# A change to a kernel

A Trainium2 kernel in raw Bass. Each change is traced through the code before it is run; then its result is given, and at the end why.

## The inputs

The reference program's inputs, by name, type and shape:

~~~text
x: float32 [1250, 512]
src: int32 [40000]
dst: int32 [40000]
edge_attr_32: float32 [40000, 32]
edge_attr_4: float32 [40000, 4]
L0_gnn_W_pre0: float32 [128, 128]
L0_gnn_b_pre0: float32 [128]
L0_gnn_W_pre1: float32 [128, 128]
L0_gnn_W_nd0: float32 [128, 128]
L0_gnn_b_nd0: float32 [128]
L0_gnn_W_nd1: float32 [128, 128]
L0_gnn_W_g1: float32 [256, 256]
L0_gnn_b_g1: float32 [256]
L0_gnn_W_g2: float32 [256, 256]
L0_gnn_b_g2: float32 [256]
L0_gnn_W_f1: float32 [32, 32]
L0_gnn_W_f2: float32 [32, 512]
L0_gnn_W_s1: float32 [384, 32]
L0_gnn_W_s2: float32 [32, 512]
L0_gnn_W_o0: float32 [128, 128]
L0_gnn_b_o0: float32 [128]
L0_gnn_W_o1: float32 [128, 128]
L0_ffn_router_w: float32 [8, 512]
L0_ffn_router_b: float32 [8]
L0_ffn_fc1_w: float32 [8, 2048, 512]
L0_ffn_fc1_b: float32 [8, 2048]
L0_ffn_fc2_w: float32 [8, 512, 1024]
L0_ffn_fc2_b: float32 [8, 512]
~~~

## The kernel

This version passes the check below. Parts that the changes do not touch are left out, as marked.

~~~python
import math
from contextlib import ExitStack
import numpy as np
import concourse.bass as bass
from concourse import mybir
F32 = mybir.dt.float32
F32R = mybir.dt.float32r
F16 = mybir.dt.float16
BF16 = mybir.dt.bfloat16
I32 = mybir.dt.int32
ALU = mybir.AluOpType
ACT = mybir.ActivationFunctionType
AXIS = mybir.AxisListType
N, D, E = 1250, 512, 40000
MUL = 128
G = 10
NG = N // G
EP = 125
EC = E // EP
# ... lines 20 to 22 left out
A_ID, B_ID, SH, ATTR = 32, 33, 34, 0
HID = 32
ROW = 3 * MUL + 4 * MUL
# ... lines 26 to 28 left out
NEXP = 8
FF = 1024
EPS = 1e-5
TILE = 256
TILE_BITS = 8
CHUNK = 3 * D + 2
UNITS = (2 * N - NEXP) // 128 + NEXP
SMALLS = NEXP - 1
BIGS = (UNITS - SMALLS) // 2
TILES = BIGS + SMALLS
SLOTS = BIGS * TILE + SMALLS * 128
ORDER = (0, 1, 10, 2, 11, 3, 12, 4, 5, 13, 6, 14, 7, 15, 8, 9, 16)
def wait(eng, sem, value):
    if isinstance(value, int) and value <= 0:
        return
    eng.wait_ge(sem, value)
def prepare(nc, a, keep, scratch):
    CB = 4
    RB = 8
    LEAD = 3
    BATCHES = EC // CB
    FRONT = 2
    NODE = ((3, 2, 2), (3, 2, 2), (3, 2, 2), (3, 2, 2), (3, 2, 2), (2, 2, 2), (2, 2, 2), (2, 2, 1), (2, 1, 1), (2, 1, 1))
    HALF = EC // 2
    with ExitStack() as ctx:
        def sb(name, shape, dt=F32):
            return ctx.enter_context(nc.sbuf_tensor(name, shape, dt))
        def ps(name, shape, dt=F32):
            return ctx.enter_context(nc.psum_tensor(name, shape, dt))
        def sem(name):
            return ctx.enter_context(nc.semaphore(name))
# ... lines 60 to 63 left out
        rank = sb("rank", [EP, G, EC])
        pos_i = sb("pos_i", [EP, EC], I32)
        part_i = sb("part_i", [EP, 2, EC], I32)
        part = sb("part", [EP, 2, EC])
# ... lines 68 to 70 left out
        iota_slot = sb("iota_slot", [EP, 128], BF16)
        in_tile = [sb(f"in_tile{k}", [EP, TILES_E], BF16) for k in range(RB * CB)]
        in_slot = [sb(f"in_slot{k}", [EP, CB, 128], BF16) for k in range(RB)]
        off_slot = sb("off_slot", [EP, CB, 128], BF16)
        small = sb("small", [EP, 5, G])
        cnt_i = sb("cnt_i", [EP, 2, G], I32)
        step_no = sb("step_no", [1, STEPS])
        step_f = sb("step_f", [1, STEPS])
        tri = sb("tri", [EP, EP])
        onesq = sb("onesq", [EP, EP])
        stats = sb("stats", [NG, G, 6])
        mv = sb("mv", [NG, G, 2])
        std = sb("std", [NG, G])
        std1 = sb("std1", [NG, G])
        rstd = sb("rstd", [NG, G])
# ... lines 86 to 96 left out
        ones_row = sb("ones_row", [1, NG])
# ... lines 98 to 139 left out
        xT_ps = sem("xT_ps")
# ... lines 141 to 214 left out
            def link(ins):
                done[0] += 1
                ins.then_inc(dve_step, 1)
                dve.wait_ge(dve_step, done[0])
# ... lines 219 to 262 left out
                dve.tensor_scalar(keep["acc"][:, t, :], keep["x"][:, t, :], mv[:, t, 0:1], rstd[:, t:t + 1],
                                  ALU.subtract, ALU.mult).then_inc(xn_ready, 1)
# ... lines 265 to 474 left out
def edges(nc, a, keep, scratch):
    U, V, R = 5, 6, 10
    with ExitStack() as ctx:
        def sb(name, shape, dt=F32):
            return ctx.enter_context(nc.sbuf_tensor(name, shape, dt))
        def ps(name, shape, dt=F32):
            return ctx.enter_context(nc.psum_tensor(name, shape, dt))
        def sem(name):
            return ctx.enter_context(nc.semaphore(name))
        rec = [sb(f"rec{k}", [128, 2, 2 * HID]) for k in range(R)]
        oh = [sb(f"oh{k}", [128, 2, NG]) for k in range(R)]
        rows = [sb(f"rows{k}", [128, 2, ROW]) for k in range(V)]
# ... lines 487 to 518 left out
        S = {n: sem(n) for n in names.split()}
# ... lines 520 to 535 left out
            def body(s):
                if exists(s + 5):
                    tables(s + 5)
            iterations(body)
        @block.gpsimd
        def _(pool):
# ... lines 542 to 552 left out
            def gather(s):
                k = s % V
                pool.wait_ge(rec_landed[s % U], 32 * (s // U + 1))
                wait(pool, S["u_ready"], s - V + 1)
                wait(pool, S["term_ready"], 6 * (s - V + 1))
                for t in range(2):
                    pool.indirect_dma_start(
                        out=rows[k][:, t, :], out_offset=None, in_=scratch["rows"],
                        in_offset=bass.IndirectOffsetOnAxis(ap=rec[s % R][:, t, B_ID:B_ID + 1].bitcast(I32), axis=0)
                    ).then_inc(rows_landed[k], 16)
# ... lines 563 to 569 left out
            def body(s):
                vectors(s, 0)
                vectors(s, 1)
                if exists(s + 5):
                    gather(s + 5)
                if exists(s + 9):
                    records(s + 9)
# ... lines 577 to 586 left out
        def _(dve):
# ... lines 588 to 656 left out
            def body(s):
# ... lines 658 to 678 left out
        def _(act):
# ... lines 680 to 694 left out
            def filters(s, t):
# ... lines 696 to 699 left out
                act.activation(fs[:, t, 0:2 * MUL], ps_f[:, 0:2 * MUL], ACT.Copy,
                               scale=rec[c][:, t, SH:SH + 1]).then_inc(S["fs_ready"], 1)
                act.activation(fs[:, t, 2 * MUL:4 * MUL], ps_f[:, 2 * MUL:4 * MUL], ACT.Copy).then_inc(S["fs_ready"], 1)
            def terms(s, t):
# ... lines 704 to 706 left out
                for m in range(3):
                    act.activation(term[s % 2][:, m, t, :], rows[k][:, t, (4 + m) * MUL:(5 + m) * MUL], ACT.Copy,
                                   scale=rec[c][:, t, SH + 1 + m:SH + 2 + m]).then_inc(S["term_ready"], 1)
# ... lines 710 to 719 left out
            def onehots(s):
# ... lines 721 to 724 left out
                for t in range(2):
                    act.activation(off[:, t:t + 1, :], keep["iota"][:, bass.ds(g, 1), :], ACT.Square, scale=-1.0,
                                   bias=rec[c][:, t, A_ID:A_ID + 1]).then_inc(S["off_ready"], 1)
# ... lines 728 to 730 left out
            def body(s):
# ... lines 732 to 750 left out
        def _(pe):
            def transposes(s):
                c = s % R
                pe.wait_ge(rec_landed[s % U], 32 * (s // U + 1))
                pe.wait_ge(S["oh_ready"], s + 1)
                wait(pe, S["recT_ready"], s)
                for t in range(2):
                    pe.transpose(ps_tr[0:NG, 1 + t, :], oh[c][:, t, :], keep["ident"][:, :])
                pe.transpose(ps_tr[0:3 * HID, 0, :], rec[c][:, :, :].rearrange("p t k -> p (t k)")[:, 0:3 * HID],
                             keep["ident"][:, :]).then_inc(S["tr_done"], 1)
# ... lines 761 to 802 left out
            def sums(s, t):
                c = s % R
                if t == 0:
                    wait(pe, S["acc_done"], s)
                    pe.wait_ge(S["w4_ready"], s + 1)
                pe.wait_ge(S["out1_done"], 2 * s + t + 1)
                pe.matmul(ps_sum[:, :], oh[c][:, t, :], feat[:, t, 0:4 * MUL], start=(t == 0), stop=False)
                pe.matmul(ps_sum[:, 0:MUL], oh[c][:, t, :], w4[:, t, :], start=False, stop=(t == 1)
                          ).then_inc(S["tile_summed"], 1)
            def body(s):
# ... lines 813 to 830 left out
            iterations(body)
def ffn(nc, a, keep, scratch, out):
# ... lines 833 to 844 stand in the diff
        def ps(name, shape, dt=F32):
            return ctx.enter_context(nc.psum_tensor(name, shape, dt))
# ... lines 847 to 905 stand in the diff
                             (bo0[:, :], a["L0_gnn_b_o0"].rearrange("(c p) -> c p", c=1)),
# ... lines 907 to 922 stand in the diff
            pool.iota(big_row[:, BIGS:TILES + 1], [[TILE, (SMALLS + 1) // 2], [0, 2]], base=TILE * BIGS,
# ... lines 924 to 941 stand in the diff
            def link(ins):
# ... lines 943 to 994 stand in the diff
            dve.tensor_tensor(gap[:, 0, :], top[:, :, 1], top[:, :, 0], ALU.subtract).then_inc(S["gap_ready"], 1)
            for t in range(G):
# ... lines 997 to 1003 stand in the diff
            link(ins)
            for e in range(NEXP):
                ins = dve.tensor_tensor_scan(rank[:, e, :], hit[:, e, :], zeros[:, :], 0.0, ALU.add, ALU.add)
            link(ins)
# ... lines 1008 to 1017 stand in the diff
            link(dve.tensor_copy(small[:, 1:3, :], cnt_i[:, 1:3, :]))
# ... lines 1019 to 1026 stand in the diff
            dve.tensor_scalar(small[:, 0, :], small[:, 0, :], -1.0, float(SLOTS - 128), ALU.mult, ALU.add)
            link(dve.tensor_tensor(odd[:, :, :], rank[:, :, :], by_expert(8), ALU.is_gt))
            dve.tensor_tensor(odd[:, :, :], odd[:, :, :], by_expert(0), ALU.mult)
            link(dve.tensor_tensor(rank[:, :, :], rank[:, :, :], by_expert(7), ALU.add))
            link(dve.tensor_tensor(rank[:, :, :], rank[:, :, :], odd[:, :, :], ALU.add))
# ... lines 1032 to 1040 stand in the diff
            dve.tensor_tensor(reach[:, :, :], *reached(big_row[:, 0:TILES], 5, TILES))
            dve.tensor_tensor(reach_odd[:, :, :], *reached(odd_row[:, :], 6, SMALLS))
            link(dve.tensor_scalar(by_odd[:, 1, :], odd_row[:, :], small[0:1, 4, NEXP - 1:NEXP], None, ALU.is_lt))
            dve.tensor_reduce(by_pair[:, :], reach[:, :, :], AXIS.X, ALU.add)
            link(dve.tensor_reduce(by_odd[:, 0, :], reach_odd[:, :, :], AXIS.X, ALU.add))
# ... lines 1046 to 1121 stand in the diff
    with ExitStack() as ctx:
        def sb(name, shape, dt=F32):
            return ctx.enter_context(nc.sbuf_tensor(name, shape, dt))
        def ps(name, shape, dt=F32):
# ... lines 1126 to 1135 stand in the diff
        b2_in = [sb(f"b2_in{i}", [2, D]) for i in range(U)]
        b2c = sb("b2c", [2, D], F32R)
        b2 = [sb(f"b2_{i}", [2, D], F32R) for i in range(U)]
# ... lines 1139 to 1141 left out
        ones2 = sb("ones2", [2, 128], F32R)
        gate = sb("gate", [128, 2, TILE])
# ... lines 1144 to 1167 stand in the diff
        @block.sync
# ... lines 1169 to 1201 stand in the diff
                s, f, _ = chunk(s, f)
                if split(s):
                    act.wait_ge(raw_in[f], 16 * s + 16)
                    act.activation(w1[f % 4][:, HI, :], raw[f][:, 0:2 * D], ACT.Copy).then_inc(S["w1_hi"], 1)
            def w2_hi(s, f):
                s, f, _ = chunk(s, f)
                if split(s):
                    act.activation(w2[f][:, HI, :], raw[f][:, 2 * D:3 * D], ACT.Copy).then_inc(S["w2_hi"], 1)
            def tokens(s, k):
                for j in range(SIZE[s]):
                    act.wait_ge(S["xT_ps"], UNIT[s] + j + 1)
                    if LARGE[s]:
                        act.activation(xT[LARGES[s] % U][:, HI, :, j * 128:(j + 1) * 128], ps_x[j][:, :, :], ACT.Copy
                                       ).then_inc(S["xT_hi"], 1)
# ... lines 1216 to 1233 stand in the diff
                    act.wait_ge(S["h_ps"], n + 1)
                    wait(act, S["a_ready"], n - 1)
                    t = 128 * SIZE[s]
                    act.activation(gate[:, f % 2, 0:t], ps_h[f % 4][:, 0, 0:t], ACT.Silu,
                                   bias=raw[f][:, 3 * D:3 * D + 1]).then_inc(S["gate_ready"], 1)
                    w1_hi(s, f + LAG)
                    if LARGE[s]:
                        act.wait_ge(S["a_ready"], n + 1)
                        act.activation(act_a[f % 4][:, HI, :], act_f[:, f % 2, :], ACT.Copy).then_inc(S["a_hi"], 1)
                    if f == LAG - 1 and has(s - 1):
                        results(s - 1)
                    w2_hi(s, f + LAG)
                    if f == 5 and has(s + 1):
                        tokens(s + 1, (k + 1) % U)
            act.wait_ge(S["set3"], 5)
            act.activation(ones2[:, :], ones_f[:, :], ACT.Copy).then_inc(S["ones_ready"], 1)
            tokens(0, 0)
            for f in range(LAG):
                w1_hi(0, f)
                w2_hi(0, f)
# ... lines 1254 to 1260 stand in the diff
            dve.memset(sign[:, :], -1.0).then_inc(S["set3"], 1)
            dve.memset(ones_f[:, :], 1.0).then_inc(S["set3"], 1)
# ... lines 1263 to 1285 left out
            def body(s, k):
                for f in range(FC):
# ... lines 1288 to 1291 left out
                    dve.scalar_tensor_tensor(product, ps_h[f % 4][:, 1, 0:t], raw[f][:, 3 * D + 1:3 * D + 2],
                                             gate[:, f % 2, 0:t], ALU.add, ALU.mult).then_inc(S["a_ready"], 1)
                    if LARGE[s]:
                        dve.wait_ge(S["a_hi"], LARGES[s] * FC + f + 1)
                        dve.tensor_tensor(act_a[f % 4][:, LO, :], act_f[:, f % 2, :],
                                          act_a[f % 4][:, HI, :].bitcast(F32), ALU.subtract).then_inc(S["a_split"], 1)
# ... lines 1298 to 1301 left out
            for f in range(LAG):
# ... lines 1303 to 1320 stand in the diff
                    for c in range(4):
                        ins = pe.transpose(ps_x[j][:, c, :], xs[:, j, c * 128:(c + 1) * 128], keep["ident"][:, :])
                    ins.then_inc(S["xT_ps"], 1)
            def up(s, k, f):
                n = s * FC + f
                if LARGE[s]:
                    pe.wait_ge(S["xT_ready"], 2 * LARGES[s] + 2)
                    pe.wait_ge(S["w1_ready"], LARGES[s] * FC + f + 1)
                else:
                    pe.wait_ge(S["x32_ready"], LITTLE[s] + 1)
                    pe.wait_ge(raw_in[f], 16 * s + 16)
# ... lines 1332 to 1366 left out
            def body(s, k):
                for f in range(FC):
                    up(s, k, f)
                    down(s, f - LAG)
                    if f == 4 and has(s + 1):
                        transposes(s + 1)
# ... lines 1373 to 1381 left out
def program(nc, a, out):
    with ExitStack() as ctx:
# ... lines 1384 to 1391 stand in the diff
        sb("ident", [128, 128])
        sb("half", [128, 1])
        with ExitStack() as gnn:
            ctx_, ctx = ctx, gnn
            sb("iota", [128, G, NG])
# ... lines 1397 to 1404 left out
            ctx = ctx_
        ffn(nc, a, keep, scratch, out)
def kernel(**inputs):
# ... lines 1408 to 1426 left out
    fc = FF // 128
# ... lines 1428 to 1431 left out
    i["b2"] = np.ascontiguousarray(np.stack([i["L0_ffn_fc2_b"]] * 2, axis=1))
# ... lines 1433 to 1438 stand in the diff
~~~

## The check

Each version is built for the chip and then run in the instruction-level simulator with its race detector on. The run must end, and the outputs must be finite and agree with the reference within bounds. A version can fail by a data race, a semaphore race, a deadlock, NaN or inf, wrong values, a read of memory that it has not written, or a refusal by the build. The simulator fills memory that was never written with NaN and refuses most reads of bytes that still belong to an earlier tile.

## Change 1, to the kernel above

~~~diff
--- before.py
+++ after.py
@@ -833,12 +833,17 @@
     with ExitStack() as ctx:
         def sb(name, shape, dt=F32):
             return ctx.enter_context(nc.sbuf_tensor(name, shape, dt))
-        plan = {"weight": sb("weight", [NG, 2, G]),
-                "slot": sb("slot", [NG, 2, G], I32),
-                "tile_expert": sb("tile_expert", [1, TILES], I32)}
-        route(nc, a, keep, scratch, plan)
+        fc = FF // 128
+        plan = {"weight": sb("weight", [128, UNITS]),
+                "token": sb("token", [128, UNITS], I32),
+                "tile_expert": sb("tile_expert", [1, TILES], I32),
+                "raw": [sb(f"raw{i}", [128, CHUNK]) for i in range(fc)],
+                "raw_in": [ctx.enter_context(nc.semaphore(f"raw_in{i}")) for i in range(fc)],
+                "xs": sb("xs_tile", [128, 2, D]),
+                "xs_in": ctx.enter_context(nc.semaphore("xs_in"))}
+        route(nc, a, keep, scratch, plan, out)
         experts(nc, a, keep, scratch, plan, out)
-def route(nc, a, keep, scratch, plan):
+def route(nc, a, keep, scratch, plan, out):
     with ExitStack() as ctx:
         def sb(name, shape, dt=F32):
             return ctx.enter_context(nc.sbuf_tensor(name, shape, dt))
@@ -847,59 +852,64 @@
         wo0 = sb("wo0", [128, MUL])
         wo1 = sb("wo1", [128, MUL])
         bo0 = sb("bo0", [1, MUL])
-        ones_row = sb("ones_row2", [1, NG])
+        ones = sb("ones2r", [128, NG])
         rw = sb("rw_s", [128, 4, NEXP])
         rb = sb("rb_s", [1, NEXP])
         eps_t = sb("eps_t2", [NG, 1])
         tri = sb("tri2", [NG, NG])
-        onesq = sb("onesq2", [NG, NG])
+        zeros = sb("zeros2", [NG, 2 * G])
+        zero_rows = sb("zero_rows", [128, D])
         big_row = sb("big_row", [1, TILES + 1])
         odd_row = sb("odd_row", [1, SMALLS])
+        iota_slot = sb("iota_place", [NG, 128])
+        iota_unit = sb("iota_unit", [NG, UNITS])
+        number = sb("number", [NG, 2, G])
+        spare = sb("spare", [128, 1])
         reach = sb("reach", [1, TILES, NEXP - 1])
         reach_odd = sb("reach_odd", [1, SMALLS, NEXP - 1])
         by_pair = sb("by_pair", [1, TILES])
         by_odd = sb("by_odd", [1, 4, SMALLS])
-        s1 = [sb(f"s1_{k}", [NG, D]) for k in range(2)]
         accT = [sb(f"accT{k}", [128, 4, NG]) for k in range(2)]
-        x3 = sb("x3", [NG, G, D])
+        x2T = [sb(f"x2T{k}", [128, 4, NG]) for k in range(2)]
+        router = sb("router", [NG, 2, NEXP])
         stats = sb("stats2", [NG, G, 6])
         mv = sb("mv2", [NG, G, 2])
-        mean = sb("mean2", [NG, G])
         std = sb("std2", [NG, G])
         rstd = sb("rstd2", [NG, G])
-        x3s = [sb(f"x3s{k}", [NG, D]) for k in range(2)]
-        x3Ts = [sb(f"x3Ts{k}", [128, 4, NG]) for k in range(2)]
+        shift = sb("shift2", [NG, G])
+        offset = sb("offset", [NG, G, NEXP])
         logit = sb("logit", [NG, G, NEXP])
         top = sb("top", [NG, G, 8])
         topi = sb("topi", [NG, G, 8], mybir.dt.uint32)
         choice = sb("choice", [NG, 2, G])
         gap = sb("gap", [NG, 3, G])
+        weight = sb("weight2", [NG, 2, G])
         hit = sb("hit", [NG, NEXP, 2 * G])
         odd = sb("odd", [NG, NEXP, 2 * G])
         rank = sb("rank2", [NG, NEXP, 2 * G])
         small = sb("small2", [NG, 9, NEXP])
-        zeros = sb("zeros2", [NG, 2 * G])
-        zero_slots = sb("zero_slots", [128, 3 * D])
         cnt_i = sb("cnt_i2", [NG, 3, NEXP], I32)
-        pos = sb("pos2", [NG, 2 * G])
+        pos_i = sb("pos_i2", [NG, 2 * G], I32)
+        part_i = sb("part_i2", [NG, 2, 2 * G], I32)
+        part = sb("part2", [NG, 2, 2 * G])
+        in_slot = sb("slot_hot2", [NG, 2 * G, 128])
+        in_unit = sb("unit_hot2", [NG, 2 * G, UNITS])
+        entry = sb("entry", [NG, 2 * G, 2, UNITS])
+        none = sb("none", [128, UNITS])
         ps_T = [ps(f"ps_T{k}", [128, 4, NG]) for k in range(2)]
         ps_o = [ps(f"ps_o{k}", [NG, 4, MUL]) for k in range(2)]
-        ps_l = [ps(f"ps_l{k}", [NG, NEXP]) for k in range(2)]
-        ps_cnt = ps("ps_cnt", [NG, 2, NEXP])
-        names = ("params_in zeros_set2 filled2 set2 tri_set dve2_step s1_ready accT_ps accT_ready o_ps x2_ready var2 std2_done x3s_ready "
-                 "x3_done x3T_ps x3T_ready l_ps l_ready gap_ready exp2_ready totals2 prefixed2 slots_ready sent")
+        ps_X = [ps(f"ps_X{k}", [128, 4, NG]) for k in range(2)]
+        ps_l = ps("ps_l", [NG, G, NEXP])
+        ps_c = ps("ps_c", [128, 4, NEXP])
+        ps_table = ps_T[0][:, :, :].rearrange("p c n -> p (c n)")[:, 0:2 * UNITS].rearrange("p (i u) -> p i u", i=2)
+        names = ("params_in set2 tri_set dve2_step accT_ps accT_ready o_ps x2_ready x2T_ps x2T_ready l_ps router_ps router_set "
+                 "var2 std2_done norm2_ready x3_ready out_set gap_ready exp2_ready totals2 prefixed2 planned slots_hot "
+                 "entries_ready table_ps tokens_ready")
         S = {n: ctx.enter_context(nc.semaphore(n)) for n in names.split()}
         block = ctx.enter_context(nc.Block())
-        def has(t):
-            return not isinstance(t, int) or t < G
-        def groups(eng, body):
-            for t in range(2):
-                body(t, t)
-            with eng.Fori(1, G // 2 - 1) as r:
-                for k in range(2):
-                    body(r * 2 + k, k)
-            for t in range(G - 2, G):
-                body(t, t % 2)
+        CONSTS = 11
+        def token_rows(table, t):
+            return [(slice(0, 112), table[t * NG:t * NG + 112, :]), (slice(112, NG), table[t * NG + 112:(t + 1) * NG, :])]
         @block.sync
         def _(sp):
             for dst, src in ((wo0[:, :], a["L0_gnn_W_o0"]), (wo1[:, :], a["L0_gnn_W_o1"]),
@@ -907,16 +917,27 @@
                              (rw[:, :, :], a["rw"].rearrange("(c p) e -> p c e", p=128)),
                              (rb[:, :], a["L0_ffn_router_b"].rearrange("(c p) -> c p", c=1))):
                 sp.dma_start(dst, src).then_inc(S["params_in"], 16)
-            sp.wait_ge(S["zeros_set2"], 1)
-            slots = scratch["x_slots"].rearrange("(k p f) d -> k p (f d)", p=128, f=3)
-            for i in range(SLOTS // 384):
-                sp.dma_start(slots[i], zero_slots[:, :]).then_inc(S["filled2"], 16)
+            sp.wait_ge(S["set2"], CONSTS)
+            sp.dma_start(scratch["x3"][N:N + 128, :], zero_rows[:, :]).then_inc(S["out_set"], 16)
+            sp.dma_start(out[N:N + 128, :], zero_rows[:, :]).then_inc(S["out_set"], 16)
+            for t in range(G):
+                sp.wait_ge(S["x2_ready"], 2 * t + 2)
+                for p, rows in token_rows(out, t):
+                    sp.dma_start(rows, keep["x"][p, t, :]).then_inc(S["out_set"], 16)
+            for t in range(G):
+                sp.wait_ge(S["x3_ready"], t + 1)
+                for p, rows in token_rows(scratch["x3"], t):
+                    sp.dma_start(rows, keep["acc"][p, t, :]).then_inc(S["out_set"], 16)
+            sp.wait_ge(S["planned"], 1)
+            e = sp.value_load(plan["tile_expert"][0:1, ORDER[0]:ORDER[0] + 1], min_val=0, max_val=NEXP - 1)
+            for f in range(FF // 128):
+                sp.dma_start(plan["raw"][f][:, :], a["wc"][bass.ds(e, 1), f:f + 1].rearrange("e f p w -> p (e f w)")
+                             ).then_inc(plan["raw_in"][f], 16)
         @block.gpsimd
         def _(pool):
-            pool.memset(zero_slots[:, :], 0.0).then_inc(S["zeros_set2"], 1)
-            pool.memset(ones_row[:, :], 1.0).then_inc(S["set2"], 1)
+            pool.memset(zero_rows[:, :], 0.0).then_inc(S["set2"], 1)
+            pool.memset(ones[:, :], 1.0).then_inc(S["set2"], 1)
             pool.memset(eps_t[:, :], EPS).then_inc(S["set2"], 1)
-            pool.memset(onesq[:, :], 1.0).then_inc(S["set2"], 1)
             pool.memset(zeros[:, :], 0.0).then_inc(S["set2"], 1)
             pool.iota(big_row[:, 0:BIGS], [[TILE, BIGS]], base=0, channel_multiplier=0,
                       allow_small_or_imprecise_dtypes=True).then_inc(S["set2"], 1)
@@ -924,18 +945,23 @@
                       channel_multiplier=0, allow_small_or_imprecise_dtypes=True).then_inc(S["set2"], 1)
             pool.iota(odd_row[:, :], [[-128, SMALLS]], base=128 * (SMALLS - 1), channel_multiplier=0,
                       allow_small_or_imprecise_dtypes=True).then_inc(S["set2"], 1)
-            pool.wait_ge(S["set2"], 7)
-            pool.affine_select(out=tri[:, :], in_=onesq[:, :], compare_op=ALU.is_ge,
+            pool.iota(iota_slot[:, :], [[1, 128]], base=0, channel_multiplier=0,
+                      allow_small_or_imprecise_dtypes=True).then_inc(S["set2"], 1)
+            pool.iota(iota_unit[:, :], [[1, UNITS]], base=0, channel_multiplier=0,
+                      allow_small_or_imprecise_dtypes=True).then_inc(S["set2"], 1)
+            pool.iota(number[:, :, :].rearrange("p i g -> p (i g)"), [[0, 2], [NG, G]], base=1, channel_multiplier=1,
+                      allow_small_or_imprecise_dtypes=True).then_inc(S["set2"], 1)
+            pool.iota(spare[:, :], [[0, 1]], base=N + 1, channel_multiplier=1,
+                      allow_small_or_imprecise_dtypes=True).then_inc(S["set2"], 1)
+            pool.wait_ge(S["set2"], CONSTS)
+            pool.affine_select(out=tri[:, :], in_=ones[0:NG, :], compare_op=ALU.is_ge,
                                fill=0.0, base=-1, pattern=[[1, NG]], channel_multiplier=-1).then_inc(S["tri_set"], 1)
-            pool.wait_ge(S["filled2"], 16 * (SLOTS // 384))
-            pool.wait_ge(S["x3_done"], G)
-            pool.wait_ge(S["slots_ready"], 1)
-            for i in range(2):
-                for t in range(G):
-                    pool.indirect_dma_start(
-                        out=scratch["x_slots"], out_offset=bass.IndirectOffsetOnAxis(ap=plan["slot"][:, i, t:t + 1], axis=0),
-                        in_=x3[:, t, :], in_offset=None).then_inc(S["sent"], 16)
-            pool.wait_ge(S["sent"], 16 * 2 * G)
+            pool.wait_ge(S["out_set"], 16 * (2 + 4 * G))
+            pool.wait_ge(S["tokens_ready"], 1)
+            for j in range(2):
+                pool.indirect_dma_start(
+                    out=plan["xs"][:, j, :], out_offset=None, in_=scratch["x3"],
+                    in_offset=bass.IndirectOffsetOnAxis(ap=plan["token"][:, j:j + 1], axis=0)).then_inc(plan["xs_in"], 16)
         @block.vector
         def _(dve):
             done = [0]
@@ -943,52 +969,32 @@
                 done[0] += 1
                 ins.then_inc(S["dve2_step"], 1)
                 dve.wait_ge(S["dve2_step"], done[0])
-            def sums(t, k):
-                wait(dve, S["accT_ps"], t - 1)
-                dve.tensor_scalar(s1[k][:, :].unsqueeze(1), keep["acc"][:, bass.ds(t, 1), :], 1.0, None, ALU.mult
-                                  ).then_inc(S["s1_ready"], 1)
-            def linear(t, k):
-                wait(dve, S["x2_ready"], 2 * t)
-                if has(t + 2):
-                    sums(t + 2, k)
-                if not isinstance(t, int) or t > 0:
-                    dve.bn_stats(stats[:, bass.ds(t - 1, 1), :].rearrange("p g s -> p (g s)"),
-                                 keep["x"][:, bass.ds(t - 1, 1), :].rearrange("p g d -> p (g d)"))
-                x_t = keep["x"][:, bass.ds(t, 1), :]
+            def statistics(t):
+                dve.wait_ge(S["x2_ready"], 2 * t + 2)
+                return dve.bn_stats(stats[:, t, :], keep["x"][:, t, :])
+            for t in range(G):
+                x_t = keep["x"][:, t, :]
                 dve.wait_ge(S["o_ps"], t + 1)
-                dve.tensor_tensor(x_t[:, :, 0:MUL], ps_o[k][:, 0:1, :], x_t[:, :, 0:MUL], ALU.add).then_inc(S["x2_ready"], 1)
-                x_v = x_t[:, :, MUL:D].rearrange("p g (u m) -> p (g m) u", m=3)
-                dve.tensor_tensor(x_v, ps_o[k][:, 1:4, :], x_v, ALU.add).then_inc(S["x2_ready"], 1)
-            sums(0, 0)
-            sums(1, 1)
-            groups(dve, linear)
-            dve.wait_ge(S["x2_ready"], 2 * G)
-            link(dve.bn_stats(stats[:, G - 1, :], keep["x"][:, G - 1, :]))
+                dve.tensor_tensor(x_t[:, MUL:D].rearrange("p (u m) -> p m u", m=3), ps_o[t % 2][:, 1:4, :],
+                                  x_t[:, MUL:D].rearrange("p (u m) -> p m u", m=3), ALU.add).then_inc(S["x2_ready"], 1)
+                dve.tensor_tensor(x_t[:, 0:MUL], ps_o[t % 2][:, 0, :], x_t[:, 0:MUL], ALU.add).then_inc(S["x2_ready"], 1)
+                if t > 0:
+                    statistics(t - 1)
+            link(statistics(G - 1))
             for t in range(G):
                 ins = dve.bn_aggr(mv[:, t, :], stats[:, t, :])
             ins.then_inc(S["var2"], 1)
             dve.wait_ge(S["var2"], 1)
-            link(dve.tensor_copy(mean[:, :], mv[:, :, 0]))
+            dve.wait_ge(S["router_set"], 1)
+            link(dve.tensor_tensor(offset[:, :, :], mv[:, :, 0:1].to_broadcast([NG, G, NEXP]),
+                                   router[:, 0:1, :].to_broadcast([NG, G, NEXP]), ALU.mult))
+            dve.wait_ge(S["l_ps"], G)
+            dve.tensor_tensor(logit[:, :, :], ps_l[:, :, :], offset[:, :, :], ALU.subtract)
             dve.wait_ge(S["std2_done"], 1)
             link(dve.reciprocal(rstd[:, :], std[:, :]))
-            def normed(t, k):
-                wait(dve, S["x3T_ps"], t - 1)
-                wait(dve, S["x3_done"], t - 1)
-                dve.tensor_scalar(x3s[k][:, :].unsqueeze(1), keep["x"][:, bass.ds(t, 1), :], mean[:, bass.ds(t, 1)],
-                                  rstd[:, bass.ds(t, 1)], ALU.subtract, ALU.mult).then_inc(S["x3s_ready"], 1)
-            def router(t, k):
-                dve.wait_ge(S["x3s_ready"], t + 1)
-                dve.tensor_scalar(x3[:, bass.ds(t, 1), :], x3s[k][:, :].unsqueeze(1), 1.0, None, ALU.mult
-                                  ).then_inc(S["x3_done"], 1)
-                if has(t + 2):
-                    normed(t + 2, k)
-                dve.wait_ge(S["l_ps"], t + 1)
-                dve.tensor_scalar(logit[:, bass.ds(t, 1), :], ps_l[k][:, :].unsqueeze(1), 1.0, None, ALU.mult
-                                  ).then_inc(S["l_ready"], 1)
-            normed(0, 0)
-            normed(1, 1)
-            groups(dve, router)
-            dve.wait_ge(S["l_ready"], G)
+            dve.scalar_tensor_tensor(shift[:, :], mv[:, :, 0], -1.0, rstd[:, :], ALU.mult, ALU.mult).then_inc(S["norm2_ready"], 1)
+            link(dve.tensor_tensor(logit[:, :, :], logit[:, :, :], rstd[:, :].unsqueeze(2).to_broadcast([NG, G, NEXP]), ALU.mult))
+            link(dve.tensor_tensor(logit[:, :, :], logit[:, :, :], router[:, 1:2, :].to_broadcast([NG, G, NEXP]), ALU.add))
             for t in range(G):
                 ins = dve.max(top[:, t, :], logit[:, t, :])
             link(ins)
@@ -997,7 +1003,7 @@
                 ins = dve.max_index(topi[:, t, :], top[:, t, :], logit[:, t, :])
             link(ins)
             link(dve.tensor_copy(choice[:, :, :], topi[:, :, 0:2].rearrange("p g i -> p i g")))
-            dve.wait_ge(S["set2"], 7)
+            dve.wait_ge(S["set2"], CONSTS)
             chosen = choice[:, :, :].rearrange("p i g -> p (i g)")
             for e in range(NEXP):
                 ins = dve.tensor_scalar(hit[:, e, :], chosen, float(e), None, ALU.is_equal)
@@ -1008,10 +1014,10 @@
             dve.tensor_copy(small[:, 0, :], rank[:, :, 2 * G - 1]).then_inc(S["totals2"], 1)
             dve.wait_ge(S["exp2_ready"], 1)
             link(dve.tensor_scalar(gap[:, 2, :], gap[:, 1, :], 1.0, None, ALU.add))
-            link(dve.reciprocal(plan["weight"][:, 0, :], gap[:, 2, :]))
-            link(dve.tensor_tensor(plan["weight"][:, 1, :], gap[:, 1, :], plan["weight"][:, 0, :], ALU.mult))
+            link(dve.reciprocal(weight[:, 0, :], gap[:, 2, :]))
+            link(dve.tensor_tensor(weight[:, 1, :], gap[:, 1, :], weight[:, 0, :], ALU.mult))
             dve.wait_ge(S["prefixed2"], 1)
-            link(dve.tensor_scalar(cnt_i[:, 0, :], ps_cnt[:, 1, :], 127.0, None, ALU.add))
+            link(dve.tensor_scalar(cnt_i[:, 0, :], ps_c[0:NG, 3, :], 127.0, None, ALU.add))
             dve.tensor_scalar(cnt_i[:, 1, :], cnt_i[:, 0, :], TILE_BITS, TILE_BITS,
                               ALU.logical_shift_right, ALU.logical_shift_left)
             link(dve.tensor_scalar(cnt_i[:, 2, :], cnt_i[:, 0, :], 128, None, ALU.bitwise_and))
@@ -1019,8 +1025,8 @@
             dve.tensor_tensor_scan(small[:, 3, :], small[:, 1, :], zeros[:, 0:NEXP], 0.0, ALU.add, ALU.add)
             link(dve.tensor_tensor_scan(small[:, 4, :], small[:, 2, :], zeros[:, 0:NEXP], 0.0, ALU.add, ALU.add))
             link(dve.tensor_tensor(small[:, 5:7, :], small[:, 3:5, :], small[:, 1:3, :], ALU.subtract))
-            dve.scalar_tensor_tensor(small[:, 7, :], ps_cnt[:, 0, :], -1.0, small[:, 5, :], ALU.add, ALU.add)
-            dve.scalar_tensor_tensor(small[:, 8, :], ps_cnt[:, 0, :], -1.0, small[:, 1, :], ALU.mult, ALU.add)
+            dve.scalar_tensor_tensor(small[:, 7, :], ps_c[0:NG, 2, :], -1.0, small[:, 5, :], ALU.add, ALU.add)
+            dve.scalar_tensor_tensor(small[:, 8, :], ps_c[0:NG, 2, :], -1.0, small[:, 1, :], ALU.mult, ALU.add)
             link(dve.tensor_tensor(small[:, 0, :], small[:, 3, :], small[:, 6, :], ALU.add))
             def by_expert(k):
                 return small[:, k, :].unsqueeze(2).to_broadcast([NG, NEXP, 2 * G])
@@ -1032,9 +1038,22 @@
             link(dve.tensor_tensor(rank[:, :, :], rank[:, :, :], hit[:, :, :], ALU.mult))
             link(dve.tensor_tensor(rank[:, 0:4, :], rank[:, 0:4, :], rank[:, 4:8, :], ALU.add))
             link(dve.tensor_tensor(rank[:, 0:2, :], rank[:, 0:2, :], rank[:, 2:4, :], ALU.add))
-            link(dve.tensor_tensor(pos[:, :], rank[:, 0, :], rank[:, 1, :], ALU.add))
-            dve.tensor_copy(plan["slot"][:, :, :], pos[:, :].rearrange("p (i g) -> p i g", i=2)
-                            ).then_inc(S["slots_ready"], 1)
+            link(dve.tensor_tensor(pos_i[:, :], rank[:, 0, :], rank[:, 1, :], ALU.add))
+            dve.tensor_scalar(part_i[:, 0, :], pos_i[:, :], 127, None, ALU.bitwise_and)
+            link(dve.tensor_scalar(part_i[:, 1, :], pos_i[:, :], 7, None, ALU.logical_shift_right))
+            link(dve.tensor_copy(part[:, :, :], part_i[:, :, :]))
+            def slots(first):
+                return dve.tensor_tensor(in_slot[:, first:first + G, :],
+                                         iota_slot[:, :].unsqueeze(1).to_broadcast([NG, G, 128]),
+                                         part[:, 0, first:first + G].unsqueeze(2).to_broadcast([NG, G, 128]), ALU.is_equal)
+            def spread(values):
+                return values.rearrange("p i g -> p (i g)").unsqueeze(2).to_broadcast([NG, 2 * G, UNITS])
+            link(dve.tensor_tensor(in_unit[:, :, :], iota_unit[:, :].unsqueeze(1).to_broadcast([NG, 2 * G, UNITS]),
+                                   part[:, 1, :].unsqueeze(2).to_broadcast([NG, 2 * G, UNITS]), ALU.is_equal))
+            dve.tensor_tensor(entry[:, :, 0, :], in_unit[:, :, :], spread(number[:, :, :]), ALU.mult)
+            dve.tensor_tensor(entry[:, :, 1, :], in_unit[:, :, :], spread(weight[:, :, :]), ALU.mult).then_inc(S["entries_ready"], 1)
+            slots(0).then_inc(S["slots_hot"], 1)
+            slots(G).then_inc(S["slots_hot"], 1)
             def reached(rows, k, n):
                 return (rows.unsqueeze(2).to_broadcast([1, n, NEXP - 1]),
                         small[0:1, k, 1:NEXP].unsqueeze(1).to_broadcast([1, n, NEXP - 1]), ALU.is_ge)
@@ -1046,76 +1065,107 @@
             link(dve.tensor_tensor(by_odd[:, 2, :], by_odd[:, 0, :], by_pair[:, BIGS:TILES], ALU.subtract))
             link(dve.tensor_tensor(by_odd[:, 3, :], by_odd[:, 2, :], by_odd[:, 1, :], ALU.mult))
             link(dve.tensor_tensor(by_pair[:, BIGS:TILES], by_pair[:, BIGS:TILES], by_odd[:, 3, :], ALU.add))
-            link(dve.tensor_copy(plan["tile_expert"][:, :], by_pair[:, :]))
+            dve.tensor_copy(plan["tile_expert"][:, :], by_pair[:, :]).then_inc(S["planned"], 1)
+            dve.wait_ge(S["table_ps"], 1)
+            link(dve.tensor_scalar(none[:, :], ps_table[:, 0, :], 0.0, spare[:, :], ALU.is_equal, ALU.mult))
+            dve.scalar_tensor_tensor(plan["token"][:, :], ps_table[:, 0, :], -1.0, none[:, :], ALU.add, ALU.add
+                                     ).then_inc(S["tokens_ready"], 1)
+            link(dve.tensor_copy(plan["weight"][:, :], ps_table[:, 1, :]))
         @block.scalar
         def _(act):
-            def linear(t, k):
+            act.preload_act_table_set("sqrt_and_others")
+            def turned_acc(t):
                 act.wait_ge(S["accT_ps"], t + 1)
                 wait(act, S["o_ps"], t - 1)
-                act.activation(accT[k][:, :, :], ps_T[k][:, :, :], ACT.Copy).then_inc(S["accT_ready"], 1)
-            groups(act, linear)
-            act.wait_ge(S["set2"], 7)
+                act.activation(accT[t % 2][:, :, :], ps_T[t % 2][:, :, :], ACT.Copy).then_inc(S["accT_ready"], 1)
+            def turned_x2(t):
+                act.wait_ge(S["x2T_ps"], t + 1)
+                wait(act, S["l_ps"], t - 1)
+                act.activation(x2T[t % 2][:, :, :], ps_X[t % 2][:, :, :], ACT.Copy).then_inc(S["x2T_ready"], 1)
+            turned_acc(0)
+            turned_acc(1)
+            act.wait_ge(S["router_ps"], 1)
+            act.activation(router[:, :, :], ps_c[0:NG, 0:2, :], ACT.Copy).then_inc(S["router_set"], 1)
+            for t in range(G):
+                if t + 2 < G:
+                    turned_acc(t + 2)
+                turned_x2(t)
+            act.wait_ge(S["set2"], CONSTS)
             act.wait_ge(S["var2"], 1)
             act.activation(std[:, :], mv[:, :, 1], ACT.Sqrt, bias=eps_t[:, :]).then_inc(S["std2_done"], 1)
-            def router(t, k):
-                act.wait_ge(S["x3T_ps"], t + 1)
-                wait(act, S["l_ps"], t - 1)
-                act.activation(x3Ts[k][:, :, :], ps_T[k][:, :, :], ACT.Copy).then_inc(S["x3T_ready"], 1)
-            groups(act, router)
+            act.preload_act_table_set("exp_and_others")
+            act.wait_ge(S["norm2_ready"], 1)
+            def normed(t):
+                act.activation(keep["acc"][:, t, :], keep["x"][:, t, :], ACT.Identity, scale=rstd[:, t:t + 1],
+                               bias=shift[:, t:t + 1]).then_inc(S["x3_ready"], 1)
+            for t in range(5):
+                normed(t)
             act.wait_ge(S["gap_ready"], 1)
             act.activation(gap[:, 1, :], gap[:, 0, :], ACT.Exp).then_inc(S["exp2_ready"], 1)
+            for t in range(5, G):
+                normed(t)
         @block.tensor
         def _(pe):
-            def transposes(t, k):
-                pe.wait_ge(S["s1_ready"], t + 1)
+            def turn_acc(t):
                 wait(pe, S["accT_ready"], t - 1)
                 for c in range(4):
-                    ins = pe.transpose(ps_T[k][:, c, :], s1[k][:, c * 128:(c + 1) * 128], keep["ident"][0:NG, 0:NG])
+                    ins = pe.transpose(ps_T[t % 2][:, c, :], keep["acc"][:, t, c * 128:(c + 1) * 128], keep["ident"][0:NG, 0:NG])
                 ins.then_inc(S["accT_ps"], 1)
-            def linear(t, k):
-                if has(t + 1):
-                    transposes(t + 1, 1 - k)
+            def turn_x2(t):
+                pe.wait_ge(S["x2_ready"], 2 * t + 2)
+                wait(pe, S["x2T_ready"], t - 1)
+                for c in range(4):
+                    ins = pe.transpose(ps_X[t % 2][:, c, :], keep["x"][:, t, c * 128:(c + 1) * 128], keep["ident"][0:NG, 0:NG])
+                ins.then_inc(S["x2T_ps"], 1)
+            def linear(t):
                 pe.wait_ge(S["accT_ready"], t + 1)
                 wait(pe, S["x2_ready"], 2 * t - 2)
-                pe.matmul(ps_o[k][:, 0, :], accT[k][:, 0, :], wo0[:, :], start=True, stop=False)
-                pe.matmul(ps_o[k][:, 0, :], ones_row[:, :], bo0[:, :], start=False, stop=True)
                 for m in range(3):
-                    ins = pe.matmul(ps_o[k][:, 1 + m, :], accT[k][:, 1 + m, :], wo1[:, :], start=True, stop=True)
-                ins.then_inc(S["o_ps"], 1)
-            transposes(0, 0)
+                    pe.matmul(ps_o[t % 2][:, 1 + m, :], accT[t % 2][:, 1 + m, :], wo1[:, :], start=True, stop=True)
+                pe.matmul(ps_o[t % 2][:, 0, :], accT[t % 2][:, 0, :], wo0[:, :], start=True, stop=False)
+                pe.matmul(ps_o[t % 2][:, 0, :], ones[0:1, :], bo0[:, :], start=False, stop=True).then_inc(S["o_ps"], 1)
+            def logits(t):
+                pe.wait_ge(S["x2T_ready"], t + 1)
+                for c in range(4):
+                    ins = pe.matmul(ps_l[:, t, :], x2T[t % 2][:, c, :], rw[:, c, :], start=(c == 0), stop=(c == 3))
+                ins.then_inc(S["l_ps"], 1)
+            turn_acc(0)
+            turn_acc(1)
             pe.wait_ge(S["params_in"], 16 * 5)
-            pe.wait_ge(S["set2"], 7)
-            groups(pe, linear)
-            def normed(t, k):
-                pe.wait_ge(S["x3s_ready"], t + 1)
-                wait(pe, S["x3T_ready"], t - 1)
-                for c in range(4):
-                    ins = pe.transpose(ps_T[k][:, c, :], x3s[k][:, c * 128:(c + 1) * 128], keep["ident"][0:NG, 0:NG])
-                ins.then_inc(S["x3T_ps"], 1)
-            def router(t, k):
-                if has(t + 1):
-                    normed(t + 1, 1 - k)
-                pe.wait_ge(S["x3T_ready"], t + 1)
-                wait(pe, S["l_ready"], t - 1)
-                for c in range(4):
-                    pe.matmul(ps_l[k][:, :], x3Ts[k][:, c, :], rw[:, c, :], start=(c == 0), stop=False)
-                pe.matmul(ps_l[k][:, :], ones_row[:, :], rb[:, :], start=False, stop=True).then_inc(S["l_ps"], 1)
-            pe.wait_ge(S["accT_ready"], G)
-            normed(0, 0)
-            groups(pe, router)
+            pe.wait_ge(S["set2"], CONSTS)
+            for c in range(4):
+                pe.matmul(ps_c[0:NG, 0, :], ones[:, :], rw[:, c, :], start=(c == 0), stop=(c == 3))
+            pe.matmul(ps_c[0:NG, 1, :], ones[0:1, :], rb[:, :], start=True, stop=True).then_inc(S["router_ps"], 1)
+            for t in range(G + 2):
+                if t < G:
+                    linear(t)
+                if t + 2 < G:
+                    turn_acc(t + 2)
+                if 1 <= t < G + 1:
+                    turn_x2(t - 1)
+                if t >= 2:
+                    logits(t - 2)
             pe.wait_ge(S["tri_set"], 1)
             pe.wait_ge(S["totals2"], 1)
-            pe.matmul(ps_cnt[:, 0, :], tri[:, :], small[:, 0, :], start=True, stop=True)
-            pe.matmul(ps_cnt[:, 1, :], onesq[:, :], small[:, 0, :], start=True, stop=True).then_inc(S["prefixed2"], 1)
+            pe.wait_ge(S["router_set"], 1)
+            pe.matmul(ps_c[0:NG, 2, :], tri[:, :], small[:, 0, :], start=True, stop=True)
+            pe.matmul(ps_c[0:NG, 3, :], ones[0:NG, :], small[:, 0, :], start=True, stop=True).then_inc(S["prefixed2"], 1)
+            pe.wait_ge(S["entries_ready"], 1)
+            pe.wait_ge(S["accT_ready"], G)
+            for c in range(2 * G):
+                if c % G == 0:
+                    pe.wait_ge(S["slots_hot"], c // G + 1)
+                ins = pe.matmul(ps_table.rearrange("p i u -> p (i u)"), in_slot[:, c, :],
+                                entry[:, c, :, :].rearrange("p i u -> p (i u)"), start=(c == 0), stop=(c == 2 * G - 1))
+            ins.then_inc(S["table_ps"], 1)
 def experts(nc, a, keep, scratch, plan, out):
     FC = FF // 128
     U = 2
     LAG = 2
-    YG = G // 2
     HI, LO = 0, 1
     LARGE = [k < BIGS for k in ORDER]
     SIZE = [2 if large else 1 for large in LARGE]
-    START = [k * TILE if k < BIGS else BIGS * TILE + (k - BIGS) * 128 for k in ORDER]
+    FIRST = [2 * k if k < BIGS else 2 * BIGS + k - BIGS for k in ORDER]
     UNIT = [sum(SIZE[:s]) for s in range(TILES + 1)]
     LARGES = [sum(LARGE[:s]) for s in range(TILES + 1)]
     LITTLE = [s - LARGES[s] for s in range(TILES + 1)]
@@ -1126,10 +1176,9 @@
             return ctx.enter_context(nc.psum_tensor(name, shape, dt))
         def sem(name):
             return ctx.enter_context(nc.semaphore(name))
-        raw = [sb(f"raw{i}", [128, CHUNK]) for i in range(FC)]
+        raw, raw_in, xs, xs_in = plan["raw"], plan["raw_in"], plan["xs"], plan["xs_in"]
         w1 = [sb(f"w1_{i}", [128, 2, 2 * D], F32R) for i in range(4)]
         w2 = [sb(f"w2_{i}", [128, 2, D], F32R) for i in range(FC)]
-        xs = sb("xs_tile", [128, 2, D])
         xT = [sb(f"xT_{i}", [128, 2, 4, TILE], F32R) for i in range(U)]
         x32 = [sb(f"x32_{i}", [128, 4, 128]) for i in range(U)]
         a32 = [sb(f"a32_{i}", [128, 128]) for i in range(4)]
@@ -1144,24 +1193,21 @@
         act_f = sb("act_f", [128, 2, TILE])
         act_a = [sb(f"act_a{i}", [128, 2, TILE], F32R) for i in range(4)]
         y = sb("y", [128, 2, D])
-        yg = [keep["acc"][:, 2 * i:2 * i + 2, :] for i in range(YG)]
         ps_h = [ps(f"ps_h{i}", [128, 2, TILE]) for i in range(4)]
         ps_y = [ps(f"ps_y{i}", [128, D]) for i in range(2)]
         ps_x = [ps(f"ps_x{i}", [128, 4, 128]) for i in range(2)]
         names = ("set3 ones_ready xT_ps xT_hi xT_ready b2c_ready b2_ready w1_hi w1_ready w2_hi w2_ready gate_ready h_ps "
-                 "x32_ready chunk_done a_ready a_hi a_split y_ps y_ready x4_first x4_done xs_in")
+                 "x32_ready chunk_done a_ready a_hi a_split y_ps y_ready")
         S = {n: sem(n) for n in names.split()}
-        raw_in = [sem(f"raw_in{i}") for i in range(FC)]
-        y_out = sem("y_out")
-        yg_in = [sem(f"yg_in{i}") for i in range(YG)]
-        stored = sem("stored")
+        added = sem("added")
+        b2_sent = [sem(f"b2_sent{i}") for i in range(U)]
         block = ctx.enter_context(nc.Block())
         def has(s):
             return 0 <= s < TILES
         def split(s):
             return has(s) and LARGE[s]
-        def rows_of(table, s):
-            return table[START[s]:START[s] + 128 * SIZE[s], :].rearrange("(j p) d -> p j d", p=128)
+        def places(s, j):
+            return slice(FIRST[s] + j, FIRST[s] + j + 1)
         def chunk(s, f):
             s, f = s + f // FC, f % FC
             return s, f, LARGES[s] * FC + f
@@ -1169,33 +1215,38 @@
         def _(sp):
             def load(s, k):
                 e = sp.value_load(plan["tile_expert"][0:1, ORDER[s]:ORDER[s] + 1], min_val=0, max_val=NEXP - 1)
-                wait(sp, S["xT_ps"], UNIT[s])
-                sp.dma_start(xs[:, 0:SIZE[s], :], rows_of(scratch["x_slots"], s)).then_inc(S["xs_in"], 16)
-                sp.dma_start(b2_in[k][:, :], a["b2"][bass.ds(e, 1)].rearrange("e p d -> p (e d)")).then_inc(S["xs_in"], 16)
-                for f in range(FC):
+                wait(sp, S["b2_ready"], s - 1)
+                sp.dma_start(b2_in[k][:, :], a["b2"][bass.ds(e, 1)].rearrange("e p d -> p (e d)")).then_inc(b2_sent[k], 16)
+                for f in range(FC if s > 0 else 0):
                     if split(s - 1):
                         sp.wait_ge(S["a_ready"], (s - 1) * FC + f + 1)
-                    elif has(s - 1):
+                    else:
                         sp.wait_ge(S["chunk_done"], LITTLE[s - 1] * FC + f + 1)
                     sp.dma_start(raw[f][:, :], a["wc"][bass.ds(e, 1), f:f + 1].rearrange("e f p w -> p (e f w)")
                                  ).then_inc(raw_in[f], 16)
             for s in range(TILES):
                 load(s, s % U)
-            for t in range(G):
-                sp.wait_ge(S["x4_done"], t + 1)
-                sp.dma_start(out[t * NG:(t + 1) * NG, :], keep["x"][:, t, :]).then_inc(stored, 16)
-            sp.wait_ge(stored, 16 * G)
         @block.gpsimd
         def _(pool):
-            pool.wait_ge(y_out, 16 * TILES)
-            for t in range(G):
-                if t >= YG:
-                    pool.wait_ge(S["x4_done"], t - YG + 1)
-                for i in range(2):
+            def gather(s):
+                if has(s):
+                    pool.wait_ge(S["xT_ps"], UNIT[s])
+                    for j in range(SIZE[s]):
+                        pool.indirect_dma_start(
+                            out=xs[:, j, :], out_offset=None, in_=scratch["x3"],
+                            in_offset=bass.IndirectOffsetOnAxis(ap=plan["token"][:, places(s, j)], axis=0)).then_inc(xs_in, 16)
+            def scatter(s):
+                for j in range(SIZE[s]):
+                    pool.wait_ge(S["y_ready"], UNIT[s] + j + 1)
+                    wait(pool, added, 16 * (UNIT[s] + j))
                     pool.indirect_dma_start(
-                        out=yg[t % YG][:, i, :], out_offset=None, in_=scratch["y_slots"],
-                        in_offset=bass.IndirectOffsetOnAxis(ap=plan["slot"][:, i, t:t + 1], axis=0)
-                    ).then_inc(yg_in[t % YG], 16)
+                        out=out, out_offset=bass.IndirectOffsetOnAxis(ap=plan["token"][:, places(s, j)], axis=0),
+                        in_=y[:, j, :], in_offset=None, compute_op=ALU.add).then_inc(added, 16)
+            gather(1)
+            for s in range(TILES):
+                gather(s + 2)
+                scatter(s)
+            pool.wait_ge(added, 16 * UNITS)
         @block.scalar
         def _(act):
             def w1_hi(s, f):
@@ -1216,18 +1267,17 @@
                     else:
                         act.activation(x32[LITTLE[s] % U][:, :, :], ps_x[j][:, :, :], ACT.Copy).then_inc(S["x32_ready"], 1)
                 wait(act, S["b2_ready"], s)
-                act.wait_ge(S["xs_in"], 32 * s + 32)
+                act.wait_ge(b2_sent[k], 16 * (s // U) + 16)
                 act.activation(b2c[:, :], b2_in[k][:, :], ACT.Copy, scale=sign[:, :]).then_inc(S["b2c_ready"], 1)
             def results(s):
-                wait(act, y_out, 16 * s)
+                wait(act, added, 16 * UNIT[s])
                 for j in range(SIZE[s]):
                     if LARGE[s]:
                         act.wait_ge(S["y_ps"], 2 * LARGES[s] + j + 1)
                     else:
                         act.wait_ge(S["chunk_done"], LITTLE[s + 1] * FC)
-                    act.activation(y[:, j, :], ps_y[j][:, :], ACT.Copy).then_inc(S["y_ready"], 1)
-                act.wait_ge(S["y_ready"], UNIT[s + 1])
-                act.dma_start(rows_of(scratch["y_slots"], s), y[:, 0:SIZE[s], :]).then_inc(y_out, 16)
+                    act.activation(y[:, j, :], ps_y[j][:, :], ACT.Copy, scale=plan["weight"][:, places(s, j)]
+                                   ).then_inc(S["y_ready"], 1)
             def body(s, k):
                 for f in range(FC):
                     n = s * FC + f
@@ -1254,7 +1304,6 @@
             for s in range(TILES):
                 body(s, s % U)
             results(TILES - 1)
-            act.wait_ge(y_out, 16 * TILES)
         @block.vector
         def _(dve):
             dve.memset(is_lo[:, :], 1.0).then_inc(S["set3"], 1)
@@ -1303,18 +1352,10 @@
                 w_lo(0, f)
             for s in range(TILES):
                 body(s, s % U)
-            for t in range(G):
-                dve.wait_ge(yg_in[t % YG], 32 * (t // YG + 1))
-                x_t = keep["x"][:, t, :]
-                dve.scalar_tensor_tensor(x_t, yg[t % YG][:, 0, :], plan["weight"][:, 0, t:t + 1], x_t,
-                                         ALU.mult, ALU.add).then_inc(S["x4_first"], 1)
-                dve.wait_ge(S["x4_first"], t + 1)
-                dve.scalar_tensor_tensor(x_t, yg[t % YG][:, 1, :], plan["weight"][:, 1, t:t + 1], x_t,
-                                         ALU.mult, ALU.add).then_inc(S["x4_done"], 1)
         @block.tensor
         def _(pe):
             def transposes(s):
-                pe.wait_ge(S["xs_in"], 32 * s + 32)
+                pe.wait_ge(xs_in, 16 * UNIT[s + 1])
                 wait(pe, S["xT_ready"], 2 * LARGES[s])
                 wait(pe, S["x32_ready"], LITTLE[s])
                 for j in range(SIZE[s]):
@@ -1384,8 +1425,7 @@
         keep = {}
         def sb(name, shape, dt=F32):
             keep[name] = ctx.enter_context(nc.sbuf_tensor(name, shape, dt))
-        scratch = {"x_slots": nc.dram_tensor("x_slots", (SLOTS, D), F32, kind="Internal").ap(),
-                   "y_slots": nc.dram_tensor("y_slots", (SLOTS, D), F32, kind="Internal").ap(),
+        scratch = {"x3": nc.dram_tensor("x3_rows", (N + 128, D), F32, kind="Internal").ap(),
                    "rows": nc.dram_tensor("node_rows", (N, ROW), F32, kind="Internal").ap()}
         sb("x", [NG, G, D])
         sb("acc", [NG, G, D])
@@ -1433,6 +1473,6 @@
     nc = _bacc.Bacc("TRN2", target_bir_lowering=False, num_devices=1)
     arrays = {"in_" + n: i[n] for n in _INS}
     a = {n: nc.dram_tensor("in_" + n, i[n].shape, mybir.dt.from_np(i[n].dtype), kind="ExternalInput").ap() for n in _INS}
-    out = nc.dram_tensor("out_x", (N, D), F32, kind="ExternalOutput").ap()
+    out = nc.dram_tensor("out_x", (N + 128, D), F32, kind="ExternalOutput").ap()
     program(nc, a, out)
-    return _run(nc, [arrays], core_ids=[0]).results[0]["out_x"]
+    return _run(nc, [arrays], core_ids=[0]).results[0]["out_x"][:N]
~~~

### Trace

1. The diff, hunk by hunk.
- `ffn`: `plan` now owns `weight` and `token` [128, UNITS], `tile_expert`, the eight `raw` buffers with `raw_in`, and `xs` with `xs_in`.
- `route` buffers: adds `zero_rows`, iotas, `x2T`, `router`, `in_slot`, `entry`, `ps_X`, `ps_c`, and `ps_table` as a view of `ps_T[0]`.
- sync and pool: store x to `out` and x3 to `scratch["x3"]`, preload tile 0 weights, gather tile 0 tokens.
- DVE, ACT, PE of `route`: unrolled; logits come from unnormalised x; a slot-to-token table is built by matmul.
- `experts`: gather per unit, weighted `y`, accumulate scatter into `out`; `y_slots`, `yg` and the final combine go.
- `program`, `kernel`: `out` has N+128 rows, sliced to N.

2. Constants. UNITS = 2492//128 + 8 = 27, SMALLS = 7, BIGS = 10, TILES = 17, SLOTS = 3456 = 27*128. `CONSTS = 11`: four memsets, three iotas for `big_row`/`odd_row`, then `iota_slot`, `iota_unit`, `number`, `spare` make 11. `out_set`: 2 zero stores, 10*2 stores to `out`, 10*2 to x3, so 42 = 2 + 4G. Both totals match.

3. PSUM in `route`. `ps_T` 2, `ps_o` 2, `ps_X` 2, `ps_l`, `ps_c`: eight tensors of at most 2048 bytes. At one bank each that is 8 of 8. It fits exactly.

4. Accumulation bits. In `ps_o` the three vector products now come first, then row 0 with `start=True` and the bias with `start=False`. The start clears bits of the whole bank, but the Trainium skill's PSUM page says data stays; rows 1 to 3 are complete, and row 0 accumulates directly after its own start. `ps_l` opens ten groups in sequence, each closed before the next. `ps_c` rows 0 and 1 are read by ACT before rows 2 and 3 are written, through `pe.wait_ge(S["router_set"], 1)`. No bank is shared by two active engines.

5. Can the unrolled PE, ACT and DVE loops deadlock? PE t=0: linear(0), turn_acc(2) on `accT_ready` 1. t=1: linear(1), turn_acc(3) on 2, turn_x2(0) on `x2_ready` 2. t=2: linear(2) needs `accT_ready` 3, which ACT gives after `accT_ps` 3 and `o_ps` 1; logits(0) needs `x2T_ready` 1, which follows. Middle, t=5: linear(5) needs turned_acc(5), which is after turned_x2(2); that needs `x2T_ps` 3 (PE t=3) and `l_ps` 1 (PE t=2). Last: t=10 turn_x2(9), t=11 logits(9). Every wait looks back, so no cycle forms.

6. Buffer reuse there. `accT[t%2]` is rewritten after `o_ps` t-1, covering linear(t-2). `ps_o[t%2]` is rewritten after `x2_ready` 2t-2, covering both reads of t-2. `x2T` and `ps_X` use t-1 likewise. ACT's `normed` overwrites `keep["acc"]`; `norm2_ready` follows `o_ps` 10, whose PE increment is behind turn_acc(9). Closed.

7. Router arithmetic. `router[:,0]` is the column sum of `rw` and `router[:,1]` is `rb`; logit = (x·rw − mean·sum)·rstd + rb. That equals the old expression up to rounding. `shift` = −mean·rstd, so Identity gives x3. `rstd` is linked before both uses on DVE. The unlinked `logit` subtraction is followed on DVE by the linked reciprocal before logit is read.

8. Table. `number` is 1 + p + 125g, matching row t*NG+p. pos gives slot = pos&127 and unit = pos>>7. The matmul takes lhsT [125,128] and rhs [125,54] over 20 steps into `ps_table`. `slots_hot` reaches 1 then 2, as c//G+1 asks. The first matmul waits `accT_ready` 10, so ACT has left `ps_T[0]`. Empty entries give −1 + (N+1+p) = N+p, in 1250..1377, inside 1378 rows. All 128 partitions of `token` and `weight` are written, and empty weights are 0. `scalar_tensor_tensor` has one PSUM tensor input; `none` is in SBUF and linked.

9. Do `FIRST` and the table agree? Large k: 256k/128 = 2k. Small: 20 + k − 10. Last, k=16: 26. ORDER[0]=0 is large with units 0 and 1, the two columns gathered in `route`; `xs_in` reaches 32 = 16*UNIT[1].

10. Handover across blocks. Tile 0 `raw` loads go out after `planned`, into buffers owned by `plan`, untouched by `route`. `FC if s > 0 else 0` avoids a second load; tile 1 gives `raw_in` 32 = 16*1+16. The pool waits for `out_set` 672 before gathering x3, which also ends the DMA reads of `zero_rows`, x and acc and orders the initial stores of `out` before any accumulate.

11. Duplicate rows in one scatter? The DMA page of the Trainium skill warns that repeated indices lose addends, and that an accumulate beside another access of the same bytes loses writes. A unit belongs to one expert, and a token's two choices are distinct experts; spare indices N+p differ by partition. Between scatters stands `wait(pool, added, 16 * (UNIT[s] + j))`.

12. Does the pool order deadlock? gather(1) on `xT_ps` 2; gather(2) on `xT_ps` UNIT[2], reached at PE body(0), f=4; scatter(0) on results(0), ACT body(1), f=1, needing `added` 0. Then gather(3), scatter(1): results(1) needs `added` 32, already reachable. transposes(3) in body(2) needs gather(3), which needs only transposes(2). Middle steps repeat this. Last: gather(17) and gather(18) are skipped, scatter(16) follows the final `results`, total 16*27.

13. `xs` and `y`. gather(s) overwrites xs after transposes(s-1); transposes waits for full counts 16*UNIT[s+1], with no later gather in flight. ACT rewrites `y` after `added` 16*UNIT[s]. `b2_in[k]` reloads after `b2_ready` s-1, meaning tile s-2 is consumed, with one semaphore per buffer. The DVE lines that produce `b2_ready` are left out.

14. keep 41476 and plan 284 give 210272, plus small left-out tensors, against about 212,800. Growth over the passing version is 56 bytes before padding. `route` peaks far lower.

15. Operands: accumulate is issued from gpsimd, as the skill demands; PSUM is untouched by pool; `preload_act_table_set` names two sets that exist. The riskiest access is the accumulate into `out`, closed by the `out_set` wait and the `added` chain. What remains is builder acceptance and near-tie routing. The forecast is a pass.

Verdict before the run: it passes the check (chance of passing: 82 in 100).

### Result

The version passed the check. It also gave the right result on a Trainium2 chip.

## Why change 1 passed

A near version failed with a semaphore race:

~~~text
SemaphoreRace: Activation (I-41875) waits for semaphore $248 b2_in >= 16, which can be met by SP (I-40630) (incremented it to 16) and also by SP (I-40644) (incremented it to 32): on hardware the wait may pass after either.
~~~

From that version to this one:

~~~diff
--- before.py
+++ after.py
@@ -1198,7 +1198,8 @@
         ps_x = [ps(f"ps_x{i}", [128, 4, 128]) for i in range(2)]
         names = ("set3 ones_ready xT_ps xT_hi xT_ready b2c_ready b2_ready w1_hi w1_ready w2_hi w2_ready gate_ready h_ps "
-                 "x32_ready chunk_done a_ready a_hi a_split y_ps y_ready b2_in")
+                 "x32_ready chunk_done a_ready a_hi a_split y_ps y_ready")
         S = {n: sem(n) for n in names.split()}
         added = sem("added")
+        b2_sent = [sem(f"b2_sent{i}") for i in range(U)]
         block = ctx.enter_context(nc.Block())
         def has(s):
@@ -1216,5 +1217,5 @@
                 e = sp.value_load(plan["tile_expert"][0:1, ORDER[s]:ORDER[s] + 1], min_val=0, max_val=NEXP - 1)
                 wait(sp, S["b2_ready"], s - 1)
-                sp.dma_start(b2_in[k][:, :], a["b2"][bass.ds(e, 1)].rearrange("e p d -> p (e d)")).then_inc(S["b2_in"], 16)
+                sp.dma_start(b2_in[k][:, :], a["b2"][bass.ds(e, 1)].rearrange("e p d -> p (e d)")).then_inc(b2_sent[k], 16)
                 for f in range(FC if s > 0 else 0):
                     if split(s - 1):
@@ -1267,5 +1268,5 @@
                         act.activation(x32[LITTLE[s] % U][:, :, :], ps_x[j][:, :, :], ACT.Copy).then_inc(S["x32_ready"], 1)
                 wait(act, S["b2_ready"], s)
-                act.wait_ge(S["b2_in"], 16 * s + 16)
+                act.wait_ge(b2_sent[k], 16 * (s // U) + 16)
                 act.activation(b2c[:, :], b2_in[k][:, :], ACT.Copy, scale=sign[:, :]).then_inc(S["b2c_ready"], 1)
             def results(s):
~~~

The easiest place to break is the `b2_in` load. The change takes `wait(sp, S["xT_ps"], UNIT[s])` away from SP. In the passing kernel that wait kept the next tile's loads behind PE's `xs_in` wait for the full `32 * s + 32`. The new `wait(sp, S["b2_ready"], s - 1)` is skipped for s = 0 and s = 1, so both first b2 loads may be in flight.

The near version counted both on one `S["b2_in"]` and waited for `16 * s + 16`. Its message names exactly that: the wait for 16 can be met by SP's increment to 16 or by the one to 32. The rule comes from the message. The DMA page of the Trainium skill agrees: engine completions of a later DMA can fill the count of an earlier one.

Here the loads alternate between `b2_sent[0]` and `b2_sent[1]`, and ACT waits for `16 * (s // U) + 16`. Load 2 is the next on `b2_sent[0]`. It waits for `b2_ready` 1, which likely follows ACT's use of tile 0; the lines that increment `b2_ready` are left out. The other shared counters stay ordered: `xs_in` by the `xT_ps` wait in `gather`, and `added` by `wait(pool, added, 16 * (UNIT[s] + j))`.

The trace in hindsight. The forecast was right, and step 13 decided it with "one semaphore per buffer", though it did not say that loads 0 and 1 overlap. It rested partly on left-out DVE lines, as it said.

Step 12 is false in "gather(3), which needs only transposes(2)". On the pool's queue gather(3) stands behind scatter(0), so it also needs `y_ready` 1 and 2 from results(0). Those come in ACT's body(1) at f = 1 and do not wait for gather(3), so no cycle forms.

The result settles the two doubts left in step 15, builder acceptance and near-tie routing, for the tested inputs. It also settles the space in step 14.

To carry over. When a wait that serialised the loads of a double buffer is loosened by one tile, check whether two DMAs can now be in flight on one semaphore. If they can, check that each buffer has its own semaphore and that its reload's increments are ordered after the wait on its previous load or after that load's own increments.
